# A change to a kernel

A Trainium2 kernel in raw Bass. Each change is traced through the code before it is run; then its result is given, and at the end why.

## The inputs

From the reference program:

~~~python
kernel_name = 'mk_vit_tower_postln_d1_tok_img1024_r4_1ee1a2'
~~~

The reference program's inputs, by name, type and shape:

~~~text
x: float32 [64, 3, 96, 96]
L0_tok_W: float32 [256, 768]
L0_tok_b: float32 [256]
L0_tok_cls_token: float32 [1, 1, 256]
L0_tok_pos_enc: float32 [1, 37, 256]
L0_attn_W_in: float32 [1024, 256]
L0_attn_conv_w: float32 [512, 1, 4]
L0_attn_conv_b: float32 [512]
L0_attn_W_x: float32 [33, 512]
L0_attn_W_dt: float32 [512, 1]
L0_attn_b_dt: float32 [512]
L0_attn_A_log: float32 [512, 16]
L0_attn_D_param: float32 [512]
L0_attn_W_out: float32 [256, 512]
L0_ffn_gate_w: float32 [32, 256]
L0_ffn_expert_gate: float32 [32, 128, 256]
L0_ffn_expert_up: float32 [32, 128, 256]
L0_ffn_expert_down: float32 [32, 256, 128]
L0_ffn_shared_gate_w: float32 [128, 256]
L0_ffn_shared_up_w: float32 [128, 256]
L0_ffn_shared_down_w: float32 [256, 128]
~~~

## The kernel

This version passes the check below. Parts that the changes do not touch are left out, as marked.

~~~python
from contextlib import ExitStack
import concourse.bass as bass
from concourse import mybir
F32 = mybir.dt.float32
BF16 = mybir.dt.bfloat16
ALU = mybir.AluOpType
ACT = mybir.ActivationFunctionType
AX = mybir.AxisListType
P = 128
IMAGES, CHANNELS, SIDE, PATCH = 64, 3, 96, 16
GRID = SIDE // PATCH
PATCHES = GRID * GRID
TOKENS = PATCHES + 1
FEATS = CHANNELS * PATCH * PATCH
DM, DI, STATES, TAPS = 256, 512, 16, 4
EXPERTS, TOPK, GROUPS, TOPG, HID = 32, 8, 8, 4, 128
PER_GROUP = EXPERTS // GROUPS
TI = 6
TILES = -(-IMAGES // TI)
N = TI * TOKENS
NB = N // 2
NP = TI * PATCHES
KF, KM, KI = FEATS // P, DM // P, DI // P
# ... lines 24 to 36 stand in the diff
        def ps(name):
            return ctx.enter_context(nc.psum_tensor(name, [P, 512], F32))
        def sem(name):
            return ctx.enter_context(nc.semaphore(name))
        tokw = sb("tokw", [P, KF, DM])
        inw = sb("inw", [P, KM, 2 * DI])
        outw = sb("outw", [P, KI, DM])
        gatew = sb("gatew", [P, KM, EXPERTS])
        sharedw = sb("sharedw", [P, WCOLS])
        xw_raw = sb("xw_raw", [P, KI, 1 + ROWS])
        xw = sb("xw", [P, KI, 3, ROWS])
        dtw = sb("dtw", [P, KI, P])
# ... lines 49 to 53 left out
        dt_scale = sb("dt_scale", [P, KI])
# ... lines 55 to 59 left out
        ident = sb("ident", [P, P])
        diag_d = sb("diag_d", [P, KI, P])
        averager = sb("averager", [P, P])
        sel = sb("sel", [SPLIT, ROWS, P], BF16)
        one_col = sb("one_col", [P, 1])
        eps_col = sb("eps_col", [P, 1])
# ... lines 66 to 68 left out
        h0 = sb("h0", [P, KM, N])
# ... lines 70 to 73 left out
        x2 = sb("x2", [P, KI, N])
        z2 = sb("z2", [P, KI, N])
        delta = sb("delta", [P, KI, N])
        soft = sb("soft", [P, KI, N])
        small = sb("small", [P, KI, N])
        series = sb("series", [P, KI, N])
        du = sb("du", [P, KI, N])
        bc_rows = sb("bc_rows", [SPLIT, N], BF16)
        w_rows = sb("w_rows", [SPLIT, N], BF16)
        rest = sb("rest", [SPLIT, N])
        mid = sb("mid", [SPLIT, N], BF16)
        decay = [sb(f"decay{q}", [P, KI * TI, TOKENS]) for q in range(2)]
        drive = [sb(f"drive{q}", [P, KI, N]) for q in range(2)]
        state = [sb(f"state{q}", [P, KI, N]) for q in range(2)]
        read = [sb(f"read{q}", [P, KI, N]) for q in range(2)]
        gated = sb("gated", [P, KI, N])
        r1 = sb("r1", [P, KM, N])
        r2 = sb("r2", [P, KM, N])
        centred = sb("centred", [P, KM, N])
        squared = sb("squared", [P, KM, N])
        rough = sb("rough", [P, N])
# ... lines 95 to 100 stand in the diff
        gsum = sb("gsum", [NB, 2, GROUPS + 8 - TOPG])
        gtop = sb("gtop", [NB, 2, 8])
        glist = sb("glist", [NB, 2, 8])
        gleft = sb("gleft", [NB, 2, GROUPS + 8 - TOPG])
        gmask = sb("gmask", [NB, 2, GROUPS])
        masked = sb("masked", [NB, 2, EXPERTS])
        etop = sb("etop", [NB, 2, 8])
        eleft = sb("eleft", [NB, 2, EXPERTS])
        wsel = sb("wsel", [NB, 2, EXPERTS])
# ... lines 110 to 116 stand in the diff
        hidw = [sb(f"hidw{q}", [P, 2, N]) for q in range(2)]
        tanh_s = sb("tanh_s", [P, N])
        act_s = sb("act_s", [P, N])
        hid_s = sb("hid_s", [P, N])
        Y = [ps("Y0"), ps("Y1")]
        GUt = ctx.enter_context(nc.psum_tensor("GU", [P, 2, 512], F32))
        GU = [GUt[:, 0, :], GUt[:, 1, :]]
        BC = [ps("BC0"), ps("BC1")]
        O = ps("O")
        W = ps("W")
        def two(bank):
            return bank[:, 0:2 * N].rearrange("p (c n) -> p c n", c=2)
# ... lines 129 to 143 left out
        z2_done = sem("z2_done")
        dt_done = sem("dt_done")
        rows_done = sem("rows_done")
        split_step = sem("split_step")
        soft_step = sem("soft_step")
# ... lines 149 to 151 left out
        delta_done = sem("delta_done")
        du_done = sem("du_done")
        y_init = sem("y_init")
        bc_done = sem("bc_done")
        decay_done = sem("decay_done")
        drive_done = sem("drive_done")
        decay_free = sem("decay_free")
        bc_free = sem("bc_free")
# ... lines 160 to 173 stand in the diff
        route_gate = sem("route_gate")
        w3_turned = sem("w3_turned")
        shared_gu = sem("shared_gu")
# ... lines 177 to 183 stand in the diff
        gu_free = sem("gu_free")
        wb_done = sem("wb_done")
        wb_free = sem("wb_free")
        hidw_free = sem("hidw_free")
        out_sent = sem("out_sent")
        LOADS = [(tokw, w_tok), (inw, w_in), (outw, w_out), (gatew, gate_w), (sharedw, shared), (xw_raw, w_x),
                 (posb, pos), (tokb, b_tok), (clsb, cls_tok), (convw, conv_w), (convb, conv_b),
                 (dt_scale, w_dt), (dt_bias, b_dt), (alog, a_log), (dpar, d_par)]
        CONSTS_POOL = 3
        CONV_OPS = KI * (TAPS - 1)
# ... lines 194 to 206 stand in the diff
            sp.sem_inc(out_sent, 16)
# ... lines 208 to 228 stand in the diff
            nc.gpsimd.memset(ident[:], 0.0).then_inc(consts_pool, 1)
            nc.gpsimd.memset(sel[:], 0.0).then_inc(consts_pool, 1)
            pool.wait_ge(consts_pool, 2)
            nc.gpsimd.affine_select(out=ident[:], in_=ident[:], compare_op=ALU.not_equal, fill=1.0, base=0,
                                    pattern=[[-1, P]], channel_multiplier=1).then_inc(consts_pool, 1)
            for part in range(3):
                nc.gpsimd.affine_select(out=sel[:], in_=sel[:], compare_op=ALU.not_equal, fill=1.0,
                                        base=-ROWS * part, pattern=[[-1, ROWS], [0, P]],
# ... lines 237 to 239 left out
            for q in range(2):
                nc.gpsimd.memset(decay[q][:], 0.0).then_inc(consts_pool, 1)
            nc.gpsimd.memset(glist[:], -2.0).then_inc(consts_pool, 1)
            nc.gpsimd.memset(gsum[:], -2.0).then_inc(consts_pool, 1)
        CONSTS_POOL = 11
        @block.tensor
# ... lines 246 to 261 stand in the diff
                    for k in range(KM):
                        mm = nc.tensor.matmul(bank[:, (c % 2) * N:(c % 2 + 1) * N], inw[:, k, c * P:(c + 1) * P],
# ... lines 264 to 383 stand in the diff
            nc.scalar.activation(aexp[:], alog[:], ACT.Exp).then_inc(aexp_done, 1)
            act.wait_ge(consts_dve, 1)
# ... lines 386 to 392 stand in the diff
                        src = Y[b][:, (c % 2) * N:(c % 2 + 1) * N]
                        nc.scalar.activation(xpad[:, c, :, TAPS - 1:PADT], src.rearrange("p (a t) -> p a t", a=TI),
# ... lines 395 to 423 stand in the diff
                    last = nc.scalar.activation(
                        decay[q][:, c * TI:(c + 1) * TI, 1:TOKENS],
# ... lines 426 to 460 stand in the diff
            dve.sem_inc(bc_free, 2)
            dve.sem_inc(gu_free, 1)
            dve.sem_inc(wb_free, 1)
            def setup():
# ... lines 465 to 486 left out
                nc.vector.tensor_scalar(rstd[:, 0:1], one_col[:], 1.0, None, ALU.mult).then_inc(setup_done, 1)
            setup()
            def split(no, bank, rows):
                base = SPLITS * no
                nc.vector.tensor_copy(rows[:], bank[0:SPLIT, 0:N]).then_inc(split_step, 1)
                dve.wait_ge(split_step, base + 1)
                nc.vector.tensor_tensor(rest[:], bank[0:SPLIT, 0:N], rows[:], ALU.subtract).then_inc(split_step, 1)
                dve.wait_ge(split_step, base + 2)
                nc.vector.tensor_copy(mid[:], rest[:]).then_inc(split_step, 1)
                dve.wait_ge(split_step, base + 3)
# ... lines 497 to 511 stand in the diff
                            dve.wait_ge(xpad_done, KI * i + c + 1)
                            dve.wait_ge(tap_done, KI * i + c + 1)
                        else:
                            dve.wait_ge(conv_done, CONV_OPS * i + KI * (k - 1) + c + 1)
# ... lines 516 to 529 stand in the diff
                nc.vector.tensor_tensor(small[:], small[:], series[:], ALU.mult).then_inc(softplus_step, 1)
                dve.wait_ge(soft_step, 3 * i + 3)
                nc.vector.tensor_scalar(soft[:], soft[:], ln_small[:], ln_small[:], ALU.max,
                                        ALU.subtract).then_inc(softplus_step, 1)
                dve.wait_ge(softplus_step, 3 * i + 2)
# ... lines 535 to 599 stand in the diff
                    done[0] += 1
                    ins.then_inc(route_step, 1)
                    dve.wait_ge(route_step, ROUTE * i + done[0])
                def gate():
                    dve.sem_inc(route_gate, 1)
# ... lines 605 to 630 left out
                for b in range(2):
                    last = nc.vector.tensor_scalar(w3[:, b], wsel[:, b:b + 1, :].broadcast_to([NB, 3, EXPERTS]),
# ... lines 633 to 663 stand in the diff
    from concourse import mybir as _mybir
# ... lines 665 to 671 left out
    x = x.reshape(TILES, TI, CHANNELS, GRID, PATCH, GRID, PATCH).transpose(0, 2, 4, 6, 1, 3, 5)
    x = x.reshape(TILES, KF, P, NP).transpose(0, 2, 1, 3)
    def expert(gate, up, down):
        e = gate.shape[0]
# ... lines 676 to 681 stand in the diff
        "b_tok": rows(a["L0_tok_b"]),
        "cls_tok": rows(a["L0_tok_cls_token"].reshape(DM)),
# ... lines 684 to 690 left out
        "a_log": rows(a["L0_attn_A_log"]).reshape(P, KI * STATES),
# ... lines 692 to 698 stand in the diff
    arrays, args = {}, []
# ... lines 700 to 708 left out
~~~

## The check

Each version is built for the chip and then run in the instruction-level simulator with its race detector on. The run must end, and the outputs must be finite and agree with the reference within bounds. A version can fail by a data race, a semaphore race, a deadlock, NaN or inf, wrong values, a read of memory that it has not written, or a refusal by the build. The simulator fills memory that was never written with NaN and refuses most reads of bytes that still belong to an earlier tile.

## Change 1, to the kernel above

~~~diff
--- before.py
+++ after.py
@@ -24,13 +24,16 @@
 PADT = TOKENS + TAPS - 1
 ROWS = 2 * STATES
 SPLIT = 3 * ROWS
-WCOLS = 4 * P + DM
-SLOTS = 4
-PAIRS = STATES // 2
+GCOLS = 4 * P
+WCOLS = GCOLS + DM
+PAIRS = EXPERTS // 2
+EARLY, LATE = 4, 4
+ROUNDS = 4
+SCANS, MIDDLE = STATES // ROUNDS, (PAIRS - EARLY - LATE) // ROUNDS
 EPS = 1e-5
 SMALL = 2.0 ** -11
 def build(nc, x, w_tok, b_tok, cls_tok, pos, w_in, conv_w, conv_b, w_x, w_dt, b_dt, a_log, d_par, w_out,
-          gate_w, experts, shared, out):
+          gate_w, experts_gu, experts_down, shared, out):
     with ExitStack() as ctx:
         def sb(name, shape, dt=F32):
             return ctx.enter_context(nc.sbuf_tensor(name, shape, dt))
@@ -95,6 +98,7 @@
         newton = sb("newton", [P, 2, N])
         rstd = sb("rstd", [P, N])
         h1 = sb("h1", [P, KM, N])
+        h1_next = sb("h1_next", [P, KM, N])
         outb = sb("outb", [P, KM, N])
         ex = sb("ex", [NB, 2, EXPERTS])
         score = sb("score", [NB, 2, EXPERTS])
@@ -110,7 +114,8 @@
         wsum = sb("wsum", [NB, 2])
         winv = sb("winv", [NB, 2])
         w3 = sb("w3", [NB, 2, 3, EXPERTS])
-        expw = [sb(f"expw{k}", [P, WCOLS]) for k in range(SLOTS)]
+        guw = [sb(f"guw{q}", [P, 2, GCOLS]) for q in range(2)]
+        downw = [sb(f"downw{q}", [P, 2, DM]) for q in range(2)]
         tanh_g = sb("tanh_g", [P, 2, N])
         act_g = sb("act_g", [P, 2, N])
         hid = sb("hid", [P, 2, N])
@@ -160,14 +165,10 @@
         read_free = sem("read_free")
         gated_done = sem("gated_done")
         outproj_done = sem("outproj_done")
-        r_done = sem("r_done")
-        mean_done = sem("mean_done")
-        centred_done = sem("centred_done")
-        squared_done = sem("squared_done")
-        var_done = sem("var_done")
-        rough_step = sem("rough_step")
-        newton_step = sem("newton_step")
-        norm_done = sem("norm_done")
+        def norm_sems(of):
+            return {n: sem(f"{of}_{n}") for n in ("sum", "mean", "centred", "squared", "var", "rough", "newton", "done")}
+        mix_norm = norm_sems("mix_norm")
+        out_norm = norm_sems("out_norm")
         logits_done = sem("logits_done")
         ex_done = sem("ex_done")
         route_step = sem("route_step")
@@ -177,7 +178,9 @@
         shared_tanh = sem("shared_tanh")
         shared_step = sem("shared_step")
         shared_down = sem("shared_down")
-        expert_in = [sem(f"expert_in{k}") for k in range(SLOTS)]
+        h1_copied = sem("h1_copied")
+        guw_in = [sem(f"guw_in{q}") for q in range(2)]
+        downw_in = [sem(f"downw_in{q}") for q in range(2)]
         gu_done = sem("gu_done")
         tanh_done = sem("tanh_done")
         act_done = sem("act_done")
@@ -194,13 +197,13 @@
         SPLITS = 4
         ROUTE = 19
         LNS = 2
-        def tiles(eng, tile):
-            tile(0, True, False)
-            with eng.Fori(1, TILES) as i:
-                tile(i, True, True)
-            tile(TILES, False, True)
-        def norm_no(i, which):
-            return 2 * i if which == 0 else 2 * i - 1
+        def periods(eng, period):
+            period(0, True, False, False)
+            period(1, True, True, False)
+            with eng.Fori(2, TILES) as i:
+                period(i, True, True, True)
+            period(TILES, False, True, True)
+            period(TILES + 1, False, False, True)
         block = ctx.enter_context(nc.Block())
         @block.sync
         def _(sp):
@@ -208,21 +211,28 @@
             for to, of in LOADS:
                 sp.dma_start(to[:], of).then_inc(weights_in, 16)
             sp.dma_start(patches[:], x[0]).then_inc(patches_in, 16)
-            def expert_pair(t, p):
-                for k in range(SLOTS):
-                    sp.wait_ge(hidw_free, 2 * (PAIRS * t + p) + k // 2 + 1)
-                    sp.dma_start(expw[k][:], experts[SLOTS * p + k]).then_inc(expert_in[k], 16)
-            def tile(t, more):
+            def pair(t, m, q):
+                sp.wait_ge(gu_done, PAIRS * t + m + 1)
+                sp.dma_start(guw[q][:], experts_gu[m]).then_inc(guw_in[q], 16)
+                sp.wait_ge(hidw_free, PAIRS * t + m + 1)
+                sp.dma_start(downw[q][:], experts_down[m]).then_inc(downw_in[q], 16)
+            def send(t):
+                sp.wait_ge(out_norm["done"], t + 1)
+                sp.dma_start(out[t], outb[:]).then_inc(out_sent, 16)
+            def tile(t, more, before):
                 if more:
                     sp.wait_ge(tok_done, t + 1)
                     sp.dma_start(patches[:], x[t + 1]).then_inc(patches_in, 16)
-                with sp.Fori(0, PAIRS) as p:
-                    expert_pair(t, p)
-                sp.wait_ge(norm_done, 2 * t + 2)
-                sp.dma_start(out[t], outb[:]).then_inc(out_sent, 16)
-            with sp.Fori(0, TILES - 1) as t:
-                tile(t, True)
-            tile(TILES - 1, False)
+                with sp.Fori(0, PAIRS // 2) as p:
+                    for q in range(2):
+                        pair(t, 2 * p + q, q)
+                if before:
+                    send(t - 1)
+            tile(0, True, False)
+            with sp.Fori(1, TILES - 1) as t:
+                tile(t, True, True)
+            tile(TILES - 1, False, True)
+            send(TILES - 1)
             sp.wait_ge(out_sent, 16 * (TILES + 1))
         @block.gpsimd
         def _(pool):
@@ -246,16 +256,18 @@
         def _(pe):
             pe.sem_inc(read_free, 2)
             pe.sem_inc(hidw_free, 2)
+            pe.sem_inc(gu_done, 2)
             pe.wait_ge(weights_in, 16 * len(LOADS))
             pe.wait_ge(consts_pool, CONSTS_POOL)
             pe.wait_ge(setup_done, 1)
-            def prologue(i):
+            def project_patches(i):
                 pe.wait_ge(patches_in, 16 * (i + 1))
                 for m in range(KM):
                     for k in range(KF):
-                        mm = nc.tensor.matmul(GU[0][:, m * NP:(m + 1) * NP], tokw[:, k, m * P:(m + 1) * P],
+                        mm = nc.tensor.matmul(BC[0][:, m * NP:(m + 1) * NP], tokw[:, k, m * P:(m + 1) * P],
                                               patches[:, k, :], start=(k == 0), stop=(k == KF - 1))
                 mm.then_inc(tok_done, 1)
+            def project_in(i):
                 pe.wait_ge(h0_done, i + 1)
                 for c in range(2 * KI):
                     bank = (Y + BC)[c // 2]
@@ -264,120 +276,158 @@
                                               h0[:, k, :], start=(k == 0), stop=(k == KM - 1))
                     if c % 2:
                         mm.then_inc(xz_done, 1)
+            def project_x(i):
                 pe.wait_ge(x2_done, i + 1)
+                pe.wait_ge(z2_done, 2 * i + 2)
                 for c in range(KI):
-                    mm = nc.tensor.matmul(GU[1][:, 0:N], dtw[:, c, :], x2[:, c, :], start=(c == 0), stop=(c == KI - 1))
+                    mm = nc.tensor.matmul(BC[0][:, 0:N], dtw[:, c, :], x2[:, c, :], start=(c == 0), stop=(c == KI - 1))
                 mm.then_inc(dt_done, 1)
                 for c in range(KI):
-                    mm = nc.tensor.matmul(W[0:SPLIT, 0:N], xw[:, c].rearrange("p a b -> p (a b)"), x2[:, c, :],
+                    mm = nc.tensor.matmul(BC[1][0:SPLIT, 0:N], xw[:, c].rearrange("p a b -> p (a b)"), x2[:, c, :],
                                           start=(c == 0), stop=(c == KI - 1))
                 mm.then_inc(rows_done, 1)
                 for c in range(KI):
                     mm = nc.tensor.matmul(Y[c // 2][:, (c % 2) * N:(c % 2 + 1) * N], diag_d[:, c, :], x2[:, c, :],
                                           start=(c % 2 == 0), stop=False, skip_group_check=True)
-                pe.wait_ge(split_step, SPLITS * 2 * i + SPLITS)
-                pe.wait_ge(z2_done, 2 * i + 2)
-            def shared_expert(i, mamba):
-                if mamba:
-                    pe.wait_ge(soft_step, 3 * i + 1)
+            def shared_gate_up(i):
+                pe.wait_ge(h1_copied, i)
                 for g in range(2):
                     for k in range(KM):
-                        mm = nc.tensor.matmul(GU[1][:, g * N:(g + 1) * N], sharedw[:, (2 * g + k) * P:(2 * g + k + 1) * P],
+                        mm = nc.tensor.matmul(GU[g][:, 0:N], sharedw[:, (2 * g + k) * P:(2 * g + k + 1) * P],
                                               h1[:, k, :], start=(k == 0), stop=(k == KM - 1))
                 mm.then_inc(shared_gu, 1)
-                pe.wait_ge(shared_step, 2 * (i - 1) + 2)
+            def shared_out(i):
                 for m in range(KM):
                     mm = nc.tensor.matmul(O[:, m * N:(m + 1) * N], sharedw[:, (4 + m) * P:(5 + m) * P], hid_s[:],
                                           start=(m == 0), stop=False, skip_group_check=True)
-                pe.wait_ge(split_step, SPLITS * 2 * i)
             def spread_bc(i, s, q):
                 pe.wait_ge(bc_free, STATES * i + s + 1)
                 for j in range(2):
                     mm = nc.tensor.matmul(BC[q][:, j * N:(j + 1) * N], sel[:, STATES * j + s, :], bc_rows[:],
                                           start=True, stop=True)
                 mm.then_inc(bc_done, 1)
-            def gate_up(i, p, s, q):
-                pe.wait_ge(gu_free, STATES * (i - 1) + s + 1)
+            def gate_up(i, m, q):
+                pe.wait_ge(gu_free, PAIRS * (i - 1) + m + 1)
+                pe.wait_ge(guw_in[q], 8 * (PAIRS * (i - 1) + m - q) + 16)
                 for j in range(2):
-                    pe.wait_ge(expert_in[2 * q + j], 16 * (PAIRS * (i - 1) + p + 1))
                     for g in range(2):
                         for k in range(KM):
                             mm = nc.tensor.matmul(GU[g][:, j * N:(j + 1) * N],
-                                                  expw[2 * q + j][:, (2 * g + k) * P:(2 * g + k + 1) * P],
+                                                  guw[q][:, j, (2 * g + k) * P:(2 * g + k + 1) * P],
                                                   h1[:, k, :], start=(k == 0), stop=(k == KM - 1))
                 mm.then_inc(gu_done, 1)
-                pe.wait_ge(wb_free, STATES * (i - 1) + s + 1)
+                pe.wait_ge(wb_free, PAIRS * (i - 1) + m + 1)
                 for j in range(2):
-                    mm = nc.tensor.matmul(W[:, j * N:(j + 1) * N], sel[:, 2 * s + j, :], w_rows[:], start=True, stop=True)
+                    mm = nc.tensor.matmul(W[:, j * N:(j + 1) * N], sel[:, 2 * m + j, :], w_rows[:], start=True, stop=True)
                 mm.then_inc(wb_done, 1)
+            def down(i, m, q):
+                pe.wait_ge(wb_free, PAIRS * (i - 1) + m + 2)
+                pe.wait_ge(downw_in[q], 8 * (PAIRS * (i - 1) + m - q) + 16)
+                for j in range(2):
+                    for c in range(KM):
+                        mm = nc.tensor.matmul(O[:, c * N:(c + 1) * N], downw[q][:, j, c * P:(c + 1) * P],
+                                              hidw[q][:, j, :], start=False, stop=False, skip_group_check=True)
+                mm.then_inc(hidw_free, 1)
             def sum_y(i, s, q):
                 pe.wait_ge(bc_free, STATES * i + s + 3)
                 for b in range(2):
                     mm = nc.tensor.matmul(Y[b][:, 0:2 * N], ident[:], read[q][:, 2 * b:2 * b + 2, :].rearrange("p c n -> p (c n)"),
                                           start=False, stop=False, skip_group_check=True)
                 mm.then_inc(read_free, 1)
-            def down(i, s, q):
-                pe.wait_ge(wb_free, STATES * (i - 1) + s + 2)
-                for j in range(2):
-                    for m in range(KM):
-                        mm = nc.tensor.matmul(O[:, m * N:(m + 1) * N], expw[2 * q + j][:, (4 + m) * P:(5 + m) * P],
-                                              hidw[q][:, j, :], start=False, stop=False, skip_group_check=True)
-                mm.then_inc(hidw_free, 1)
-            def norm(no, source):
-                pe.wait_ge(r_done, no + 1)
+            def mean(no, sems, source, bank):
+                pe.wait_ge(sems["sum"], no + 1)
                 for k in range(KM):
-                    mm = nc.tensor.matmul(GU[1][:, 0:N], averager[:], source[:, k, :], start=(k == 0), stop=(k == KM - 1))
-                mm.then_inc(mean_done, 1)
-                pe.wait_ge(squared_done, no + 1)
+                    mm = nc.tensor.matmul(bank[:, 0:N], averager[:], source[:, k, :], start=(k == 0), stop=(k == KM - 1))
+                mm.then_inc(sems["mean"], 1)
+            def variance(no, sems, bank):
+                pe.wait_ge(sems["squared"], no + 1)
                 for k in range(KM):
-                    mm = nc.tensor.matmul(W[:, 0:N], averager[:], squared[:, k, :], start=(k == 0), stop=(k == KM - 1))
-                mm.then_inc(var_done, 1)
-            def tile(i, mamba, moe):
-                if mamba:
-                    prologue(i)
-                if moe:
-                    shared_expert(i, mamba)
-                def first(p, s, q):
-                    if mamba:
-                        spread_bc(i, s, q)
-                    if moe:
-                        gate_up(i, p, s, q)
-                def second(s, q):
-                    if mamba:
-                        sum_y(i, s, q)
-                    if moe:
-                        down(i, s, q)
-                first(0, 0, 0)
-                with pe.Fori(0, PAIRS - 1) as p:
-                    first(p, 2 * p + 1, 1)
-                    second(2 * p, 0)
-                    first(p + 1, 2 * p + 2, 0)
-                    second(2 * p + 1, 1)
-                first(PAIRS - 1, STATES - 1, 1)
-                second(STATES - 2, 0)
-                second(STATES - 1, 1)
-                if moe:
-                    norm(norm_no(i, 1), r2)
-                if mamba:
-                    pe.wait_ge(gated_done, 2 * i + 2)
-                    for m in range(KM):
-                        for c in range(KI):
-                            mm = nc.tensor.matmul(GU[0][:, m * N:(m + 1) * N], outw[:, c, m * P:(m + 1) * P],
-                                                  gated[:, c, :], start=(c == 0), stop=(c == KI - 1))
-                    mm.then_inc(outproj_done, 1)
-                    norm(norm_no(i, 0), r1)
-                    pe.wait_ge(norm_done, norm_no(i, 0) + 1)
-                    for b in range(2):
-                        for k in range(KM):
-                            mm = nc.tensor.matmul(BC[1][0:NB, b * EXPERTS:(b + 1) * EXPERTS], h1[:, k, b * NB:(b + 1) * NB],
-                                                  gatew[:, k, :], start=(k == 0), stop=(k == KM - 1))
-                    mm.then_inc(logits_done, 1)
-                    pe.wait_ge(route_step, ROUTE * (i + 1))
-                    for b in range(2):
-                        mm = nc.tensor.transpose(BC[0][0:SPLIT, b * NB:(b + 1) * NB],
-                                                 w3[:, b].rearrange("p a e -> p (a e)"), ident[0:NB, 0:NB])
-                    mm.then_inc(w3_turned, 1)
-            tiles(pe, tile)
+                    mm = nc.tensor.matmul(bank[:, 0:N], averager[:], squared[:, k, :], start=(k == 0), stop=(k == KM - 1))
+                mm.then_inc(sems["var"], 1)
+            def project_out(i):
+                pe.wait_ge(gated_done, 2 * i + 2)
+                for m in range(KM):
+                    for c in range(KI):
+                        mm = nc.tensor.matmul(BC[0][:, m * N:(m + 1) * N], outw[:, c, m * P:(m + 1) * P],
+                                              gated[:, c, :], start=(c == 0), stop=(c == KI - 1))
+                mm.then_inc(outproj_done, 1)
+            def logits(i):
+                pe.wait_ge(mix_norm["done"], i + 1)
+                for b in range(2):
+                    for k in range(KM):
+                        mm = nc.tensor.matmul(Y[1][0:NB, b * EXPERTS:(b + 1) * EXPERTS], h1_next[:, k, b * NB:(b + 1) * NB],
+                                              gatew[:, k, :], start=(k == 0), stop=(k == KM - 1))
+                mm.then_inc(logits_done, 1)
+            def turn_weights(i):
+                pe.wait_ge(route_step, ROUTE * (i + 1))
+                for b in range(2):
+                    mm = nc.tensor.transpose(BC[0][0:SPLIT, b * NB:(b + 1) * NB],
+                                             w3[:, b].rearrange("p a e -> p (a e)"), ident[0:NB, 0:NB])
+                mm.then_inc(w3_turned, 1)
+            def period(i, mixer, experts, last):
+                def pair(m):
+                    if experts:
+                        gate_up(i, m, m % 2)
+                        if m:
+                            down(i, m - 1, (m - 1) % 2)
+                if experts:
+                    shared_gate_up(i)
+                    pe.wait_ge(split_step, SPLITS * 2 * i)
+                if last:
+                    mean(i - 2, out_norm, r2, Y[0])
+                if mixer:
+                    project_patches(i)
+                if experts:
+                    pe.wait_ge(shared_step, 2 * (i - 1) + 2)
+                pair(0)
+                if experts:
+                    shared_out(i)
+                if last:
+                    variance(i - 2, out_norm, Y[1])
+                if mixer:
+                    if last:
+                        pe.wait_ge(out_norm["done"], i - 1)
+                    project_in(i)
+                pair(1)
+                pair(2)
+                if mixer:
+                    project_x(i)
+                pair(3)
+                if mixer:
+                    pe.wait_ge(split_step, SPLITS * 2 * i + SPLITS)
+                    pe.wait_ge(soft_step, 3 * i + 1)
+                    spread_bc(i, 0, 0)
+                    spread_bc(i, 1, 1)
+                def scan_round(p, final):
+                    for k in range(SCANS):
+                        s, m = SCANS * p + k, EARLY + MIDDLE * p + k // 2
+                        if experts and k % 2 == 0:
+                            gate_up(i, m, k // 2)
+                        if mixer:
+                            if not (final and k >= SCANS - 2):
+                                spread_bc(i, s + 2, k % 2)
+                            sum_y(i, s, k % 2)
+                        if experts and k % 2 == 0:
+                            down(i, m - 1, 1 - k // 2)
+                with pe.Fori(0, ROUNDS - 1) as p:
+                    scan_round(p, False)
+                scan_round(ROUNDS - 1, True)
+                pair(PAIRS - 4)
+                if mixer:
+                    project_out(i)
+                pair(PAIRS - 3)
+                if mixer:
+                    mean(i, mix_norm, r1, BC[1])
+                pair(PAIRS - 2)
+                if mixer:
+                    variance(i, mix_norm, Y[0])
+                    logits(i)
+                pair(PAIRS - 1)
+                if experts:
+                    down(i, PAIRS - 1, 1)
+                if mixer:
+                    turn_weights(i)
+            periods(pe, period)
         @block.scalar
         def _(act):
             act.wait_ge(weights_in, 16 * len(LOADS))
@@ -386,7 +436,7 @@
             nc.scalar.activation(ln_small[:], small_col[:], ACT.Ln, bias=one_col[:]).then_inc(aexp_done, 1)
             act.wait_ge(consts_pool, CONSTS_POOL)
             act.wait_ge(setup_done, 1)
-            def prologue(i):
+            def read_x(i):
                 for b in range(2):
                     act.wait_ge(xz_done, 4 * i + b + 1)
                     for c in range(2 * b, 2 * b + 2):
@@ -395,29 +445,27 @@
                                              ACT.Copy).then_inc(xpad_done, 1)
                         nc.scalar.activation(conv[:, c, :], src, ACT.Identity, scale=convw[:, c, TAPS - 1:TAPS],
                                              bias=convb[:, c:c + 1]).then_inc(tap_done, 1)
+            def tanh_z(i):
                 for b in range(2):
                     act.wait_ge(xz_done, 4 * i + 3 + b)
                     nc.scalar.activation(half_tanh_z[:, 2 * b:2 * b + 2, :], two(BC[b]), ACT.Tanh,
                                          scale=0.5).then_inc(z_tanh, 1)
+            def tanh_conv(i):
                 act.wait_ge(conv_done, CONV_OPS * (i + 1))
                 nc.scalar.activation(half_tanh[:], conv[:], ACT.Tanh, scale=0.5).then_inc(conv_tanh, 1)
+            def softplus(i):
                 act.wait_ge(dt_done, i + 1)
                 for c in range(KI):
-                    nc.scalar.activation(soft[:, c, :], GU[1][:, 0:N], ACT.Abs, scale=dt_scale[:, c:c + 1],
+                    nc.scalar.activation(soft[:, c, :], BC[0][:, 0:N], ACT.Abs, scale=dt_scale[:, c:c + 1],
                                          bias=dt_bias[:, c:c + 1])
-                    last = nc.scalar.activation(delta[:, c, :], GU[1][:, 0:N], ACT.Relu, scale=dt_scale[:, c:c + 1],
+                    last = nc.scalar.activation(delta[:, c, :], BC[0][:, 0:N], ACT.Relu, scale=dt_scale[:, c:c + 1],
                                                 bias=dt_bias[:, c:c + 1])
                 last.then_inc(soft_step, 1)
                 act.wait_ge(soft_step, 3 * i + 1)
                 nc.scalar.activation(soft[:], soft[:], ACT.Exp, scale=-1.0).then_inc(soft_step, 1)
-                act.wait_ge(soft_step, 3 * i + 2)
                 act.wait_ge(small_done, i + 1)
                 nc.scalar.activation(series[:], small[:], ACT.Identity, scale=-0.5, bias=one_col[:]).then_inc(series_done, 1)
                 nc.scalar.activation(soft[:], soft[:], ACT.Ln, bias=one_col[:]).then_inc(soft_step, 1)
-                act.wait_ge(delta_done, i + 1)
-            def shared_expert(i):
-                act.wait_ge(shared_gu, i)
-                nc.scalar.activation(tanh_s[:], GU[1][:, 0:N], ACT.Tanh, scale=0.5).then_inc(shared_tanh, 1)
             def decays(i, s, q):
                 act.wait_ge(decay_free, STATES * i + s + 1)
                 for c in range(KI):
@@ -426,35 +474,63 @@
                         delta[:, c, :].rearrange("p (a t) -> p a t", a=TI)[:, :, 1:TOKENS],
                         ACT.Exp, scale=aneg[:, s, c:c + 1])
                 last.then_inc(decay_done, 1)
-            def tanhs(i, s):
-                act.wait_ge(gu_done, STATES * (i - 1) + s + 1)
+            def tanhs(i, m):
+                act.wait_ge(gu_done, PAIRS * (i - 1) + m + 3)
                 nc.scalar.activation(tanh_g[:], two(GU[0]), ACT.Tanh, scale=0.5).then_inc(tanh_done, 1)
-            def norm(no):
-                act.wait_ge(centred_done, no + 1)
-                nc.scalar.activation(squared[:], centred[:], ACT.Square).then_inc(squared_done, 1)
-                act.wait_ge(var_done, no + 1)
-                nc.scalar.activation(rough[:], W[:, 0:N], ACT.Ln, bias=eps_col[:]).then_inc(rough_step, 1)
-                act.wait_ge(rough_step, 2 * no + 1)
-                nc.scalar.activation(rough[:], rough[:], ACT.Exp, scale=-0.5).then_inc(rough_step, 1)
-            def tile(i, mamba, moe):
-                if mamba:
-                    prologue(i)
-                if moe:
-                    shared_expert(i)
-                with act.Fori(0, PAIRS) as p:
-                    for q in range(2):
-                        if mamba:
-                            decays(i, 2 * p + q, q)
-                        if moe:
-                            tanhs(i, 2 * p + q)
-                if moe:
-                    norm(norm_no(i, 1))
-                if mamba:
-                    norm(norm_no(i, 0))
+            def square(no, sems):
+                act.wait_ge(sems["centred"], no + 1)
+                nc.scalar.activation(squared[:], centred[:], ACT.Square).then_inc(sems["squared"], 1)
+            def rough_rstd(no, sems, bank):
+                act.wait_ge(sems["var"], no + 1)
+                nc.scalar.activation(rough[:], bank[:, 0:N], ACT.Ln, bias=eps_col[:]).then_inc(sems["rough"], 1)
+                act.wait_ge(sems["rough"], 2 * no + 1)
+                nc.scalar.activation(rough[:], rough[:], ACT.Exp, scale=-0.5).then_inc(sems["rough"], 1)
+            def period(i, mixer, experts, last):
+                def pair(m):
+                    if experts:
+                        tanhs(i, m)
+                if experts:
+                    act.wait_ge(shared_gu, i)
+                    nc.scalar.activation(tanh_s[:], GU[0][:, 0:N], ACT.Tanh, scale=0.5).then_inc(shared_tanh, 1)
+                if last:
+                    square(i - 2, out_norm)
+                pair(0)
+                if last:
+                    rough_rstd(i - 2, out_norm, Y[1])
+                if mixer:
+                    read_x(i)
+                    tanh_z(i)
+                pair(1)
+                if mixer:
+                    tanh_conv(i)
+                pair(2)
+                if mixer:
+                    softplus(i)
+                pair(3)
+                if mixer:
+                    act.wait_ge(delta_done, i + 1)
+                with act.Fori(0, ROUNDS) as p:
+                    for k in range(SCANS):
+                        if mixer:
+                            decays(i, SCANS * p + k, k % 2)
+                        if experts and k % 2 == 0:
+                            tanhs(i, EARLY + MIDDLE * p + k // 2)
+                pair(PAIRS - 4)
+                pair(PAIRS - 3)
+                if mixer:
+                    square(i, mix_norm)
+                pair(PAIRS - 2)
+                if mixer:
+                    rough_rstd(i, mix_norm, Y[0])
                     act.wait_ge(logits_done, i + 1)
-                    nc.scalar.activation(ex[:], BC[1][0:NB, 0:2 * EXPERTS].rearrange("p (b e) -> p b e", b=2), ACT.Exp,
+                    nc.scalar.activation(ex[:], Y[1][0:NB, 0:2 * EXPERTS].rearrange("p (b e) -> p b e", b=2), ACT.Exp,
                                          scale=-1.0).then_inc(ex_done, 1)
-            tiles(act, tile)
+                pair(PAIRS - 1)
+                if mixer:
+                    if experts:
+                        act.wait_ge(out_norm["sum"], i)
+                    nc.scalar.activation(h1[:], h1_next[:], ACT.Copy).then_inc(h1_copied, 1)
+            periods(act, period)
         @block.vector
         def _(dve):
             dve.sem_inc(decay_free, 2)
@@ -497,15 +573,16 @@
                 nc.vector.tensor_copy(rows[ROWS:2 * ROWS, :], mid[ROWS:2 * ROWS, :])
                 nc.vector.tensor_tensor(rows[2 * ROWS:SPLIT, :], rest[2 * ROWS:SPLIT, :], mid[2 * ROWS:SPLIT, :],
                                         ALU.subtract).then_inc(split_step, 1)
-            def prologue(i):
+            def tokens(i):
                 dve.wait_ge(tok_done, i + 1)
                 for m in range(KM):
                     h0m = h0[:, m, :].rearrange("p (a t) -> p a t", a=TI)
                     nc.vector.tensor_tensor(
-                        h0m[:, :, 1:TOKENS], GU[0][:, m * NP:(m + 1) * NP].rearrange("p (a t) -> p a t", a=TI),
+                        h0m[:, :, 1:TOKENS], BC[0][:, m * NP:(m + 1) * NP].rearrange("p (a t) -> p a t", a=TI),
                         posb[:, m:m + 1, 1:TOKENS].broadcast_to([P, TI, PATCHES]), ALU.add)
                     last = nc.vector.tensor_copy(h0m[:, :, 0:1], posb[:, m:m + 1, 0:1].broadcast_to([P, TI, 1]))
                 last.then_inc(h0_done, 1)
+            def convolve(i):
                 for k in range(TAPS - 1):
                     for c in range(KI):
                         if k == 0:
@@ -516,14 +593,15 @@
                         convc = conv[:, c, :].rearrange("p (a t) -> p a t", a=TI)
                         nc.vector.scalar_tensor_tensor(convc, xpad[:, c, :, k:k + TOKENS], convw[:, c, k:k + 1],
                                                        convc, ALU.mult, ALU.add).then_inc(conv_done, 1)
+            def silu_z(i):
                 for b in range(2):
                     dve.wait_ge(z_tanh, 2 * i + b + 1)
                     nc.vector.scalar_tensor_tensor(z2[:, 2 * b:2 * b + 2, :], half_tanh_z[:, 2 * b:2 * b + 2, :], 1.0,
                                                    two(BC[b]), ALU.add, ALU.mult).then_inc(z2_done, 1)
+            def silu_conv(i):
                 dve.wait_ge(conv_tanh, i + 1)
                 nc.vector.scalar_tensor_tensor(x2[:], half_tanh[:], 1.0, conv[:], ALU.add, ALU.mult).then_inc(x2_done, 1)
-                dve.wait_ge(rows_done, i + 1)
-                split(2 * i, W, bc_rows)
+            def softplus(i):
                 dve.wait_ge(soft_step, 3 * i + 2)
                 nc.vector.tensor_scalar(small[:], soft[:], SMALL, None, ALU.min).then_inc(small_done, 1)
                 dve.wait_ge(series_done, i + 1)
@@ -535,65 +613,64 @@
                 nc.vector.tensor_tensor(soft[:], soft[:], small[:], ALU.add).then_inc(softplus_step, 1)
                 dve.wait_ge(softplus_step, 3 * i + 3)
                 nc.vector.tensor_tensor(delta[:], delta[:], soft[:], ALU.add).then_inc(delta_done, 1)
+            def delta_x(i):
                 dve.wait_ge(delta_done, i + 1)
                 nc.vector.scalar_tensor_tensor(du[:], x2[:], 0.5, delta[:], ALU.mult, ALU.mult).then_inc(du_done, 1)
                 dve.wait_ge(du_done, i + 1)
             def shared_expert(i):
                 dve.wait_ge(shared_tanh, i)
-                nc.vector.scalar_tensor_tensor(act_s[:], tanh_s[:], 1.0, GU[1][:, 0:N], ALU.add,
+                nc.vector.scalar_tensor_tensor(act_s[:], tanh_s[:], 1.0, GU[0][:, 0:N], ALU.add,
                                                ALU.mult).then_inc(shared_step, 1)
                 dve.wait_ge(shared_step, 2 * (i - 1) + 1)
-                nc.vector.scalar_tensor_tensor(hid_s[:], act_s[:], 0.5, GU[1][:, N:2 * N], ALU.mult,
+                nc.vector.scalar_tensor_tensor(hid_s[:], act_s[:], 0.5, GU[1][:, 0:N], ALU.mult,
                                                ALU.mult).then_inc(shared_step, 1)
-            def step(i, s, q, mamba, moe):
-                g = STATES * i + s
-                m = STATES * (i - 1) + s
-                if mamba:
-                    dve.wait_ge(bc_done, g + 1)
-                    nc.vector.tensor_tensor(drive[q][:], du[:], BC[q][:, None, 0:N].broadcast_to([P, KI, N]),
-                                            ALU.mult).then_inc(drive_done, 1)
-                if moe:
-                    dve.wait_ge(tanh_done, m + 1)
-                    nc.vector.scalar_tensor_tensor(act_g[:], tanh_g[:], 1.0, two(GU[0]), ALU.add,
-                                                   ALU.mult).then_inc(act_done, 1)
-                if mamba:
-                    dve.wait_ge(decay_done, g + 1)
-                    dve.wait_ge(drive_done, g + 1)
-                    nc.vector.tensor_tensor_scan(state[q][:].rearrange("p c n -> p (c n)"),
-                                                 decay[q][:].rearrange("p a t -> p (a t)"),
-                                                 drive[q][:].rearrange("p c n -> p (c n)"), 0.0,
-                                                 ALU.mult, ALU.add).then_inc(decay_free, 1)
-                if moe:
-                    dve.wait_ge(act_done, m + 1)
-                    nc.vector.tensor_tensor(hid[:], act_g[:], two(GU[1]), ALU.mult).then_inc(gu_free, 1)
-                if mamba:
-                    dve.wait_ge(decay_free, g + 3)
-                    dve.wait_ge(read_free, g + 1)
-                    nc.vector.tensor_tensor(read[q][:], state[q][:], BC[q][:, None, N:2 * N].broadcast_to([P, KI, N]),
-                                            ALU.mult).then_inc(bc_free, 1)
-                if moe:
-                    dve.wait_ge(gu_free, m + 2)
-                    dve.wait_ge(wb_done, m + 1)
-                    dve.wait_ge(hidw_free, m + 1)
-                    nc.vector.tensor_tensor(hidw[q][:], hid[:], two(W), ALU.mult).then_inc(wb_free, 1)
-            def norm(no, source, to):
-                dve.wait_ge(mean_done, no + 1)
-                nc.vector.tensor_tensor(centred[:], source[:], GU[1][:, None, 0:N].broadcast_to([P, KM, N]),
-                                        ALU.subtract).then_inc(centred_done, 1)
-                dve.wait_ge(rough_step, 2 * no + 2)
+            def drives(i, s, q):
+                dve.wait_ge(bc_done, STATES * i + s + 1)
+                nc.vector.tensor_tensor(drive[q][:], du[:], BC[q][:, None, 0:N].broadcast_to([P, KI, N]),
+                                        ALU.mult).then_inc(drive_done, 1)
+            def scan(i, s, q):
+                dve.wait_ge(decay_done, STATES * i + s + 1)
+                dve.wait_ge(drive_done, STATES * i + s + 1)
+                nc.vector.tensor_tensor_scan(state[q][:].rearrange("p c n -> p (c n)"),
+                                             decay[q][:].rearrange("p a t -> p (a t)"),
+                                             drive[q][:].rearrange("p c n -> p (c n)"), 0.0,
+                                             ALU.mult, ALU.add).then_inc(decay_free, 1)
+            def reads(i, s, q):
+                dve.wait_ge(decay_free, STATES * i + s + 3)
+                dve.wait_ge(read_free, STATES * i + s + 1)
+                nc.vector.tensor_tensor(read[q][:], state[q][:], BC[q][:, None, N:2 * N].broadcast_to([P, KI, N]),
+                                        ALU.mult).then_inc(bc_free, 1)
+            def act_gate(i, m):
+                dve.wait_ge(tanh_done, PAIRS * (i - 1) + m + 1)
+                nc.vector.scalar_tensor_tensor(act_g[:], tanh_g[:], 1.0, two(GU[0]), ALU.add,
+                                               ALU.mult).then_inc(act_done, 1)
+            def times_up(i, m):
+                dve.wait_ge(act_done, PAIRS * (i - 1) + m + 1)
+                nc.vector.tensor_tensor(hid[:], act_g[:], two(GU[1]), ALU.mult).then_inc(gu_free, 1)
+            def times_weight(i, m, q):
+                dve.wait_ge(gu_free, PAIRS * (i - 1) + m + 2)
+                dve.wait_ge(wb_done, PAIRS * (i - 1) + m + 1)
+                dve.wait_ge(hidw_free, PAIRS * (i - 1) + m + 1)
+                nc.vector.tensor_tensor(hidw[q][:], hid[:], two(W), ALU.mult).then_inc(wb_free, 1)
+            def centre(no, sems, source, bank):
+                dve.wait_ge(sems["mean"], no + 1)
+                nc.vector.tensor_tensor(centred[:], source[:], bank[:, None, 0:N].broadcast_to([P, KM, N]),
+                                        ALU.subtract).then_inc(sems["centred"], 1)
+            def normalise(no, sems, bank, to):
+                dve.wait_ge(sems["rough"], 2 * no + 2)
                 base = 4 * no
-                nc.vector.scalar_tensor_tensor(newton[:, 0, :], W[:, 0:N], EPS, rough[:], ALU.add,
-                                               ALU.mult).then_inc(newton_step, 1)
-                dve.wait_ge(newton_step, base + 1)
-                nc.vector.tensor_tensor(newton[:, 1, :], newton[:, 0, :], rough[:], ALU.mult).then_inc(newton_step, 1)
-                dve.wait_ge(newton_step, base + 2)
+                nc.vector.scalar_tensor_tensor(newton[:, 0, :], bank[:, 0:N], EPS, rough[:], ALU.add,
+                                               ALU.mult).then_inc(sems["newton"], 1)
+                dve.wait_ge(sems["newton"], base + 1)
+                nc.vector.tensor_tensor(newton[:, 1, :], newton[:, 0, :], rough[:], ALU.mult).then_inc(sems["newton"], 1)
+                dve.wait_ge(sems["newton"], base + 2)
                 nc.vector.tensor_scalar(newton[:, 0, :], newton[:, 1, :], -0.5, 1.5, ALU.mult,
-                                        ALU.add).then_inc(newton_step, 1)
-                dve.wait_ge(newton_step, base + 3)
-                nc.vector.tensor_tensor(rstd[:], newton[:, 0, :], rough[:], ALU.mult).then_inc(newton_step, 1)
-                dve.wait_ge(newton_step, base + 4)
+                                        ALU.add).then_inc(sems["newton"], 1)
+                dve.wait_ge(sems["newton"], base + 3)
+                nc.vector.tensor_tensor(rstd[:], newton[:, 0, :], rough[:], ALU.mult).then_inc(sems["newton"], 1)
+                dve.wait_ge(sems["newton"], base + 4)
                 nc.vector.tensor_tensor(to[:], centred[:], rstd[:, None, :].broadcast_to([P, KM, N]),
-                                        ALU.mult).then_inc(norm_done, 1)
+                                        ALU.mult).then_inc(sems["done"], 1)
             def router(i):
                 done = [0]
                 def in_turn(ins):
@@ -633,31 +710,79 @@
                                                    winv[:, b:b + 1], 0.5, ALU.mult, ALU.mult)
                 last.then_inc(route_step, 1)
                 assert done[0] + 1 == ROUTE, done
-            def tile(i, mamba, moe):
-                if mamba:
-                    prologue(i)
-                if moe:
+            def period(i, mixer, experts, last):
+                def pair(m):
+                    if experts:
+                        act_gate(i, m)
+                        times_up(i, m)
+                        times_weight(i, m, m % 2)
+                if experts:
                     shared_expert(i)
-                with dve.Fori(0, PAIRS) as p:
-                    for q in range(2):
-                        step(i, 2 * p + q, q, mamba, moe)
-                if moe:
-                    dve.wait_ge(hidw_free, STATES * i + 2)
-                    nc.vector.tensor_tensor(r2[:], two(O), h1[:], ALU.add).then_inc(r_done, 1)
-                    dve.wait_ge(out_sent, 16 * i)
-                    norm(norm_no(i, 1), r2, outb)
-                if mamba:
+                if last:
+                    centre(i - 2, out_norm, r2, Y[0])
+                if mixer:
+                    tokens(i)
+                pair(0)
+                if last:
+                    dve.wait_ge(out_sent, 16 * (i - 1))
+                    normalise(i - 2, out_norm, Y[1], outb)
+                if mixer:
+                    convolve(i)
+                    silu_z(i)
+                pair(1)
+                if mixer:
+                    silu_conv(i)
+                pair(2)
+                if mixer:
+                    dve.wait_ge(rows_done, i + 1)
+                    split(2 * i, BC[1], bc_rows)
+                    softplus(i)
+                pair(3)
+                if mixer:
+                    delta_x(i)
+                    drives(i, 0, 0)
+                def scan_round(p, final):
+                    for k in range(SCANS):
+                        s, m = SCANS * p + k, EARLY + MIDDLE * p + k // 2
+                        if mixer:
+                            scan(i, s, k % 2)
+                        if experts and k % 2 == 0:
+                            act_gate(i, m)
+                        if mixer and not (final and k == SCANS - 1):
+                            drives(i, s + 1, 1 - k % 2)
+                        if experts and k % 2 == 0:
+                            times_up(i, m)
+                        if mixer:
+                            reads(i, s, k % 2)
+                        if experts and k % 2 == 0:
+                            times_weight(i, m, k // 2)
+                with dve.Fori(0, ROUNDS - 1) as p:
+                    scan_round(p, False)
+                scan_round(ROUNDS - 1, True)
+                if mixer:
                     dve.wait_ge(read_free, STATES * i + STATES + 2)
                     for b in range(2):
                         nc.vector.scalar_tensor_tensor(gated[:, 2 * b:2 * b + 2, :], two(Y[b]), 0.5,
                                                        z2[:, 2 * b:2 * b + 2, :], ALU.mult, ALU.mult).then_inc(gated_done, 1)
+                pair(PAIRS - 4)
+                if mixer:
                     dve.wait_ge(outproj_done, i + 1)
-                    nc.vector.tensor_tensor(r1[:], two(GU[0]), h0[:], ALU.add).then_inc(r_done, 1)
-                    norm(norm_no(i, 0), r1, h1)
+                    nc.vector.tensor_tensor(r1[:], two(BC[0]), h0[:], ALU.add).then_inc(mix_norm["sum"], 1)
+                pair(PAIRS - 3)
+                if mixer:
+                    centre(i, mix_norm, r1, BC[1])
+                pair(PAIRS - 2)
+                if mixer:
+                    normalise(i, mix_norm, Y[0], h1_next)
                     router(i)
+                pair(PAIRS - 1)
+                if experts:
+                    dve.wait_ge(hidw_free, PAIRS * i + 2)
+                    nc.vector.tensor_tensor(r2[:], two(O), h1[:], ALU.add).then_inc(out_norm["sum"], 1)
+                if mixer:
                     dve.wait_ge(w3_turned, i + 1)
                     split(2 * i + 1, BC[0], w_rows)
-            tiles(dve, tile)
+            periods(dve, period)
 def kernel(**inputs):
     import numpy as _np
     import concourse.bacc as _bacc
@@ -676,6 +801,8 @@
         g, u = (w.transpose(0, 2, 1).reshape(e, KM, P, HID).transpose(0, 2, 1, 3).reshape(e, P, KM * HID)
                 for w in (gate, up))
         return _np.concatenate([g, u, down.transpose(0, 2, 1)], axis=2)
+    experts = expert(a["L0_ffn_expert_gate"], a["L0_ffn_expert_up"], a["L0_ffn_expert_down"])
+    experts = experts.reshape(PAIRS, 2, P, WCOLS).transpose(0, 2, 1, 3)
     given = {
         "x": x,
         "w_tok": rows(a["L0_tok_W"].T),
@@ -692,7 +819,8 @@
         "d_par": rows(a["L0_attn_D_param"]),
         "w_out": rows(a["L0_attn_W_out"].T),
         "gate_w": rows(a["L0_ffn_gate_w"].T),
-        "experts": expert(a["L0_ffn_expert_gate"], a["L0_ffn_expert_up"], a["L0_ffn_expert_down"]),
+        "experts_gu": experts[..., 0:GCOLS],
+        "experts_down": experts[..., GCOLS:WCOLS],
         "shared": expert(*(a[f"L0_ffn_shared_{n}_w"][None] for n in ("gate", "up", "down")))[0],
     }
     nc = _bacc.Bacc("TRN2", target_bir_lowering=False, num_devices=1)
~~~

### Trace

1. Hunks, in order.
   - Constants: `PAIRS` 8→16, `EARLY`/`LATE` 4, `ROUNDS` 4, `SCANS` 4, `MIDDLE` 2.
   - SBUF: adds `h1_next`, `guw`, `downw`; drops `expw`.
   - Semaphores: `mix_norm` and `out_norm` sets, `h1_copied`, `guw_in`, `downw_in`.
   - `tiles` becomes `periods`: mixer of tile i, experts of tile i-1, output norm of tile i-2.
   - Sync: `pair`, `send`, `tile`.
   - PE: extra `gu_done` +2; patches, dt and out-projection move to BC[0], rows to BC[1], norms to Y/BC[1], logits to Y[1].
   - Scalar: new order, the `h1` copy, one `soft_step` wait removed.
   - Vector: step split into parts, same bank moves.
   - Host: experts paired and cut in two arrays.

2. Space and host shapes. N = 222. `expw` was 4·768·4 = 12288 B per partition; `guw` is 8192 and `downw` 4096, the same sum. `h1_next` adds 1776 B, small growth. PSUM keeps Y0, Y1, two GU, BC0, BC1, O and W: eight banks. `experts.reshape(PAIRS, 2, P, WCOLS).transpose(0, 2, 1, 3)` gives [16,128,2,768]; cutting at 512 matches both tiles. Slot j of pair m is expert 2m+j, matching `sel[:, 2 * m + j, :]`. The upload lines are left out; the dictionary order matches the new signature.

3. Do weight loads overwrite live slots? `gu_done` starts at 2. Loads m=0 and 1 need 1 and 2 and go at once; m=2 needs 3, so gate_up(0) has finished with `guw[0]`. `hidw_free` likewise makes `downw` m wait for down(m-2). PE waits `8 * (PAIRS * (i - 1) + m - q) + 16`: m=0→16, m=1→16 on the other slot, m=2→32, m=15→128. Each slot's next load follows its consumer, so no two loads share an unfinished count. In the rounds m = 4+2p+k//2 with q = k//2: p=0 gives 4, 5; p=3 gives 10, 11; parity holds. Downs run 3..10 there, then 11..14 in the late pairs and 15 alone.

4. Can Sync stall the rest? Period i needs x[i], issued at the start of tile i-1 after `tok_done` i. Before it stands send(i-3), needing `out_norm["done"]` ≥ i-2, reached in period i-1. Vector's `out_sent` wait is 16·(i-1): at i=2 the initial 16, at i=3 also send(0), at i=12 ten sends plus the initial 16. The cycle does not close.

5. `h1`. Scalar copies it at the end of period i after `out_norm["sum"]` ≥ i, which follows Vector's r2 read; r2 waits `hidw_free` ≥ 16i+2, all downs and hence all gate_ups. The source `h1_next` is complete since `logits_done` follows `mix_norm["done"]`. PE's next use, in period i+1, waits `h1_copied` ≥ i+1. Overwriting `h1_next` in the next period comes after PE passed that wait. Ordered both ways.

6. GU and W. `shared_gate_up` writes both GU banks; down(15) of the previous period waited for times_weight(15), after times_up(15). Pair(0) follows `shared_step` ≥ 2i. Each gate_up then waits times_up(m-1) through `gu_free` and times_weight(m-1) through `wb_free`. Scalar waits `gu_done` m+3 with the initial 2, hence gate_up(m). `tanh_g` is rewritten only after gate_up(m+1), itself after times_up(m).

7. Y and BC through a period.
   - Mean of i-2 writes Y[0]: the previous reader was mix normalise, and logits waited its `done`.
   - Patches into BC[0]: `split_step` ≥ 8i means the w_rows split has read it.
   - Variance writes Y[1]: the logits read by Exp precedes the routing chain awaited by `turn_weights`, assuming the unshown router consumes `ex`.
   - `project_in` waits `out_norm["done"]` ≥ i-1 and `h0_done`, freeing Y and BC[0].
   - dt and rows wait `z2_done` 2i+2; Y's diagonal follows `x2_done`.
   - Spreads wait `split_step` 8i+4 and `soft_step` 3i+1, so BC[1] and BC[0] have been read.
   - `project_out` waits `gated_done`, after all reads of BC. Mix mean on BC[1] and variance on Y[0] follow these too.
   The Trainium skill on PSUM says two engines colliding in a bank is an error without arbitration; these waits keep each bank to one engine at a time.

8. O. `shared_out` starts the bank once, and m=1 overwrites since its bits are clear, as the Trainium skill's PSUM rules state for `first_mm`. down(0) comes in pair(1), after it. The old O was read by r2: PE waited `out_norm["sum"]` in `mean` for i ≥ 2, and at i=1 nothing preceded.

9. Removed wait: Scalar no longer waits `soft_step` 3i+2 before Ln. `small_done` is raised by Vector after its own wait on 3i+2, so the Exp result is complete and Vector has read `soft`.

10. Scan interleave by hand, p=0. k=0: PE runs gate_up(4); spread(2) and sum_y(0) need reads(0). Vector runs scan(0), act_gate(4), drives(1) on the spread issued beforehand, times_up(4), reads(0), times_weight(4), whose `hidw_free` needs down(2), done in pair(3). Scalar has decays(0), then tanhs(4). No circle. k=2: gate_up(5) needs times_up(4); times_weight(5) needs down(3), queued in k=0. Last round: spreads stop at s=15 (k=1), drives stop after 15; both match. decays(s) needs scan(s-2).

11. Late part. Vector: gated, pair 12, r1, pair 13, centre, pair 14, normalise, router, pair 15. PE and Scalar carry the same order; each head wait is met by earlier entries. Would `rough`, `centred` or `squared` clash between norms? The out norm's `done` is awaited by PE before mixing, and the mix `done` before logits, so they alternate. In period 11, with no mixer, PE reaches period 12 through `out_norm["sum"]` 11, issued after normalise(9) waited its own Newton steps.

12. Period 12 has mixer and experts false, so three inner `Fori` loops have empty bodies. Nothing printed forbids this; whether the builder objects is not shown and cannot carry a verdict.

13. Weighing: no fault follows. The riskiest new access is the copy over `h1` while tile i-1's experts and residual still use it; `act.wait_ge(out_norm["sum"], i)` closes it. The residual doubt is the empty loops and left-out router lines. The forecast is a pass.

Verdict before the run: it passes the check (chance of passing: 80 in 100).

### Result

The version passed the check.

## Why change 1 passed

A near version failed with a data race:

~~~text
PsumBankConflict: PSUM bank conflict (core 0): DVE READ(BC0) and the earlier PE WRITE(BC0) both use PSUM bank 4, partitions 0-31, and nothing orders them: the earlier instruction is PE instruction #131 and engine DVE is only synchronized with PE instructions through #122.
Prior Instruction I-455 :  PE Matmult out=[dt.float32@BC0_set:[[512, 128], [1, 216]]] in=[dt.float32@patches_set+864:[[1296, 128], [1, 216]], dt.float32@tokw_set+1024:[[1536, 128], [1, 128]]] start_tensor_calc=False stop_tensor_calc=False tile_size=(128, 128) tile_position=(0, 0) 
[cut]
~~~

From that version to this one:

~~~diff
--- before.py
+++ after.py
@@ -298,5 +298,4 @@
                 mm.then_inc(shared_gu, 1)
             def shared_out(i):
-                pe.wait_ge(shared_step, 2 * (i - 1) + 2)
                 for m in range(KM):
                     mm = nc.tensor.matmul(O[:, m * N:(m + 1) * N], sharedw[:, (4 + m) * P:(5 + m) * P], hid_s[:],
@@ -374,8 +373,11 @@
                 if experts:
                     shared_gate_up(i)
+                    pe.wait_ge(split_step, SPLITS * 2 * i)
                 if last:
                     mean(i - 2, out_norm, r2, Y[0])
                 if mixer:
                     project_patches(i)
+                if experts:
+                    pe.wait_ge(shared_step, 2 * (i - 1) + 2)
                 pair(0)
                 if experts:
~~~

The easiest place to break is BC[0] at the seam between two periods. Vector ends period i-1 with `split(2 * i + 1, BC[0], w_rows)` in that period's own numbering, which reads BC[0] twice. Early in period i, after `shared_gate_up(i)`, PE runs `project_patches(i)`, now writing BC[0].

The other PE waits there do not cover that read. `patches_in` concerns only the load. `h1_copied` follows Scalar's copy, which waits at most for `out_norm["sum"]`, and Vector raises that before the split. `pe.wait_ge(split_step, SPLITS * 2 * i)` closes it: 4 steps per split and 2 splits per period give 8i once the w_rows split of period i-1 is complete.

The near version lacks this line. The other difference, the moved `shared_step` wait, stands after `project_patches(i)` in both versions and so does not bear on this message. The message names a PE write to BC0 from `patches` and `tokw`, unordered with a DVE read of BC0, with DVE synchronized only through PE #122. The DVE instruction is not named. The numbers place it in the w_rows split of period 0. PE executes 122 matmuls and transposes in period 0, and the last of them raises `w3_turned`, for which the split waits. The four matmuls of `shared_gate_up(1)` follow, then those of `project_patches(1)`, whose fifth is #131: `patches_set+864` is 4 · 216, so k = 4. The `tokens` read waits for `tok_done` and so for these matmuls.

The rule is in the message: one PSUM bank, overlapping partitions, no order. The Trainium skill's PSUM page adds that the hardware does not arbitrate such accesses. The near version on a chip: not run.

The trace in hindsight. The forecast was right. Step 7 decided it: "`split_step` ≥ 8i means the w_rows split has read it" is exactly the line the near version lacks, and the count holds. Step 7 also leaned on the left-out router lines ("assuming the unshown router consumes `ex`"), and step 2 on the partly unseen upload and argument dictionary. The pass settles step 12's doubt: the three empty `Fori` bodies of period 12 are accepted by this builder and simulator. It also shows that the router and upload lines serve in the simulator; a chip run is not run.

To carry over. When a change moves a matmul into a PSUM bank that another engine reads at the end of the previous loop period, find the wait on PE whose count includes that last read; a wait on an earlier step of the reading engine does not cover it.
